# A change to a kernel

A Trainium2 kernel in raw Bass. Each change is traced through the code before it is run; then its result is given, and at the end why.

## The inputs

The reference program's inputs, by name, type and shape:

~~~text
x: float32 [6250, 64]
src: int32 [200000]
dst: int32 [200000]
edge_attr_5: float32 [200000, 5]
L0_gnn_lin_w: float32 [64, 192]
L0_gnn_att_src: float32 [3, 64]
L0_gnn_att_dst: float32 [3, 64]
L0_gnn_lin_edge_w: float32 [5, 192]
L0_gnn_att_edge: float32 [3, 64]
L0_gnn_gat_bias: float32 [192]
L0_gnn_w1: float32 [192, 64]
L0_gnn_b1: float32 [64]
L0_gnn_ln1_g: float32 [64]
L0_gnn_ln1_b: float32 [64]
L0_gnn_w2: float32 [64, 64]
L0_gnn_b2: float32 [64]
L0_gnn_ln2_g: float32 [64]
L0_gnn_ln2_b: float32 [64]
L2_gnn_W1: float32 [128, 64]
L2_gnn_b1: float32 [64]
L2_gnn_W2: float32 [64, 64]
L2_gnn_b2: float32 [64]
L3_gnn_fc_weight: float32 [64, 64]
~~~

## The kernel

This version passes the check below. Parts that the changes do not touch are left out, as marked.

~~~python
from contextlib import ExitStack
import concourse.bass as bass
from concourse import mybir
F32, BF16, I32 = mybir.dt.float32, mybir.dt.bfloat16, mybir.dt.int32
ALU, ACT, AX = mybir.AluOpType, mybir.ActivationFunctionType, mybir.AxisListType
P = 128
N, E, D = 6250, 200000, 64
HEADS, EDIM = 3, 5
SLOPE, EPS = 0.2, 1e-5
BIG = 1e38
STREAMS, PER = 2, 4
U = STREAMS * PER
BUFS = 4
# ... lines 14 to 17 left out
ROWP = 98
ROWT = TILES // ROWP
ROWE = ROWT * P
# ... lines 21 to 25 left out
KEEP, RESET, END, KINDS = 0, 1, 2, 3
# ... lines 27 to 29 left out
TW = D + HEADS + 1
# ... lines 31 to 39 left out
        self.logit = s.sb("logit", [P, TILES, HEADS])
# ... lines 41 to 54 left out
        self.logit = s.sb("logit", [P, NB, WW])
# ... lines 56 to 58 left out
        self.ident = s.sb("ident", [P, P])
def loop_steps(eng, body, skew):
    first = max(1, -(-skew // BUFS))
    for step in range(first * BUFS):
        body(step // BUFS, step % BUFS)
    with eng.Fori(first, LOOPS) as k:
        for j in range(BUFS):
            body(k, j)
    for step in range(CHUNKS, CHUNKS + skew):
        body(step // BUFS, step % BUFS)
def stage(k, j, skew):
    rounds, b = divmod(j - skew, BUFS)
    k = k + rounds if rounds else k
    c = k * BUFS + b
    if isinstance(k, int) and not 0 <= c < CHUNKS:
        return None
    return c, k, b
def upto(c, back=0, layer=0):
    return layer * CHUNKS + c + (BUFS + 1 - back)
# ... lines 78 to 80 left out
def gather_pass(pool, rows, index, table, width, index_ready, rows_in, layer=0):
    def step(k, j):
        c, k, b = stage(k, j, 0)
        pool.wait_ge(index_ready, layer * CHUNKS + c + 1)
        pool.nop(nofuse=True)
# ... lines 86 to 104 left out
def linker(eng, sem):
    count = [0]
    def link(ins):
        count[0] += 1
        ins.then_inc(sem, 1)
# ... lines 110 to 127 left out
def phase_flags(nc, m, d):
    with ExitStack() as ctx:
# ... lines 130 to 132 left out
        flags = s.sb("flags", [ROWP, KINDS, ROWE], BF16)
# ... lines 134 to 138 left out
        def _(sp):
# ... lines 140 to 142 left out
            for kind in range(KINDS):
                sp.wait_ge(flags_ready, kind + 1)
                sp.dma_start(d["flags"][kind, :].rearrange("(p e) -> p e", p=ROWP), flags[:, kind, :]).then_inc(stored, 16)
# ... lines 146 to 164 left out
        def _(dve):
# ... lines 166 to 174 left out
            nc.vector.tensor_scalar(flags[:, KEEP, :], prev[:, :], 0.0, None, ALU.is_equal).then_inc(flags_ready, 1)
            nc.vector.tensor_scalar(flags[:, RESET, :], prev[:, :], -BIG, None, ALU.mult).then_inc(flags_ready, 1)
            nc.vector.tensor_scalar(flags[:, END, :], nxt[:, :], -BIG, None, ALU.mult).then_inc(flags_ready, 1)
def phase_search(nc, m, d):
    with ExitStack() as ctx:
# ... lines 180 to 192 left out
        def _(sp):
            sp.dma_start(firsts[:, :], d["group_first"].unsqueeze(0).broadcast_to([P, GROUPS])).then_inc(loaded, 16)
            sp.dma_start(cross_i[:, :], d["dst_rows"][1 + HALF * P:2 + HALF * P].unsqueeze(0).broadcast_to([P, 1])).then_inc(loaded, 16)
            sp.dma_start(shared16[:, :], d["flags"][KEEP, HALF * P:HALF * P + 1].unsqueeze(0).broadcast_to([P, 1])).then_inc(loaded, 16)
# ... lines 197 to 263 left out
def phase_table(nc, m, d, edge):
    with ExitStack() as ctx:
# ... lines 266 to 285 left out
        def _(sp):
# ... lines 287 to 289 left out
            sp.dma_start(att[:, 0, :], d["att_src"].rearrange("h c -> (h c)").unsqueeze(0).broadcast_to([D, HEADS * D])).then_inc(weights_in, 16)
            sp.dma_start(att[:, 1, :], d["att_dst"].rearrange("h c -> (h c)").unsqueeze(0).broadcast_to([D, HEADS * D])).then_inc(weights_in, 16)
            sp.dma_start(edge_w[:, :, :].rearrange("p a b -> p (a b)"), d["lin_edge_w"].rearrange("h c -> (h c)").unsqueeze(0).broadcast_to([P, EDIM * HEADS * D])).then_inc(weights_in, 16)
            sp.dma_start(att_e[:, :], d["att_edge"].rearrange("h c -> (h c)").unsqueeze(0).broadcast_to([P, HEADS * D])).then_inc(weights_in, 16)
# ... lines 294 to 306 left out
        def _(pe):
            pe.wait_ge(h_ready, 1)
            pe.wait_ge(folded_ready, 1)
            for b in range(NB + 1):
                if b < NB:
                    if b >= 2:
                        pe.wait_ge(taken, b - 1)
                    nc.tensor.transpose(ps_t[:, b % 2, 0:P], m.h[:, b, :], m.ident[:, :]).then_inc(transposed, 1)
# ... lines 315 to 319 left out
        def _(dve):
# ... lines 321 to 323 left out
            for a in range(2):
                link(nc.vector.tensor_tensor(prod[:, :], lin_w[:, :], att[:, a, :], ALU.mult))
                ins = nc.vector.tensor_reduce(out=folded[:, a * HEADS:(a + 1) * HEADS], in_=prod[:, :].rearrange("p (h c) -> p h c", h=HEADS), axis=AX.X, op=ALU.add)
                if a == 0:
                    link(ins)
                else:
                    ins.then_inc(folded_ready, 1)
# ... lines 331 to 346 left out
            nc.vector.tensor_copy(table[:, :, D:D + HEADS], m.logit[:, :, 0:HEADS]).then_inc(table_ready, 1)
def phase_dest(nc, m, d, edge):
    with ExitStack() as ctx:
# ... lines 350 to 357 left out
        logit = s.sb("logit", [P, ROWT, ROWP])
# ... lines 359 to 361 left out
        ps_z = s.ps("ps_z", [ROWP, ROWE])
        ps_w = s.ps("ps_w", [P, ROWT, P])
        value_ready, node_out, scattered, keep_in, loaded, first_in, entry_in = (s.sem(n) for n in ("value_ready", "node_out", "scattered", "keep_in", "loaded", "first_in", "entry_in"))
        logit_ready, logit_t, logit_taken, spread_ready, spread_t, joined = (s.sem(n) for n in ("logit_ready", "logit_t", "logit_taken", "spread_ready", "spread_t", "joined"))
        tail_ready, tail_out, carry_ready, carry_out, sums_ready, stored, gathered, chain = (s.sem(n) for n in ("tail_ready", "tail_out", "carry_ready", "carry_out", "sums_ready", "stored", "gathered", "chain"))
        A = ROWT // PER
        by_row = lambda a, hd: edge.logit[:, :, hd].rearrange("p (k a s i) -> p a i s k", a=A, s=STREAMS, i=PER)[:, a]
        split = lambda t, a: t.rearrange("p (a i) (s k) -> p a i s k", a=A, s=STREAMS)[:, a]
# ... lines 370 to 372 left out
        def _(sp):
            sp.dma_start(first_dst[:, :], d["dst_rows"][1:1 + ROWS].rearrange("(p e) -> p e", p=ROWP)[:, 0:2]).then_inc(first_in, 16)
            sp.dma_start(keep[:, :], d["flags"][KEEP, :].rearrange("(p e) -> p e", p=ROWP)).then_inc(keep_in, 16)
# ... lines 376 to 395 left out
        def _(act):
            for hd in range(HEADS):
                if hd >= 1:
                    act.wait_ge(logit_t, hd)
                for a in range(A):
                    nc.scalar.copy(split(logit[:, :, :], a), by_row(a, hd)).then_inc(logit_ready, 1)
                act.wait_ge(logit_t, hd + 1)
                nc.scalar.copy(logit_r[:, hd, :], ps_z[:, :]).then_inc(logit_taken, 1)
        @block.tensor
        def _(pe):
            for hd in range(HEADS):
                pe.wait_ge(logit_ready, (hd + 1) * A)
                if hd >= 1:
                    pe.wait_ge(logit_taken, hd)
                for t in range(ROWT):
                    last = nc.tensor.transpose(ps_z[:, t * P:(t + 1) * P], logit[:, t, :], m.ident[:, :])
                last.then_inc(logit_t, 1)
            pe.wait_ge(tail_ready, 2)
            pe.wait_ge(logit_taken, HEADS)
            nc.tensor.matmul(ps_z[0:HEADS, 0:ROWP], tail[:, :], m.ident[0:ROWP, 0:ROWP], start=True, stop=True)
            nc.tensor.matmul(ps_z[0:HEADS, P:P + ROWP], whole[:, 0:1].broadcast_to([ROWP, HEADS]), m.ident[0:ROWP, 0:ROWP], start=True, stop=True).then_inc(tail_out, 1)
            pe.wait_ge(carry_ready, 1)
            nc.tensor.matmul(ps_z[:, 512:512 + HEADS], carry_t[:, 0:ROWP], m.ident[0:HEADS, 0:HEADS], start=True, stop=True).then_inc(carry_out, 1)
            for hd in range(HEADS):
# ... lines 420 to 422 left out
                for t in range(ROWT):
                    last = nc.tensor.transpose(ps_w[:, t, 0:ROWP], spread[:, hd % 2, t * P:(t + 1) * P], m.ident[0:ROWP, 0:ROWP])
                last.then_inc(spread_t, 1)
        @block.vector
        def _(dve):
            link = linker(dve, chain)
            link(nc.vector.memset(value[:, :, :], 0.0))
            nc.vector.tensor_copy(value[:, :, 0:HEADS], m.logit[:, :, HEADS:WW]).then_inc(value_ready, 1)
# ... lines 431 to 439 left out
            link(nc.vector.tensor_copy(tail_t[:, :], ps_z[0:HEADS, 0:ROWP]))
            link(nc.vector.tensor_copy(whole_t[:, :], ps_z[0:HEADS, P:P + ROWP]))
            nc.vector.tensor_tensor_scan(carry_t[:, 1:ROWP + 1], whole_t[:, :], tail_t[:, :], 0.0, ALU.mult, ALU.add).then_inc(carry_ready, 1)
            dve.wait_ge(carry_out, 1)
            link(nc.vector.tensor_copy(carry[:, :], ps_z[:, 512:512 + HEADS]))
# ... lines 445 to 456 left out
def phase_gat(nc, m, d, edge):
    with ExitStack() as ctx:
        s = Scope(nc, ctx, "ga")
        SH = STREAMS * HEADS
        rows = s.sb("rows", [P, BUFS, U * TW])
        index = s.sb("index", [P, BUFS, U], I32)
        keep = s.sb("keep", [P, BUFS, PER * P], BF16)
        flags = s.sb("flags", [SH, BUFS, KINDS, PER * P], BF16)
        total = s.sb("total", [P, 2, PER, SH])
        logit = s.sb("logit", [P, BUFS, PER, SH])
        running = s.sb("running", [SH, 2, PER * P])
        top = s.sb("top", [SH, 2, PER * P])
        fall = s.sb("fall", [SH, BUFS, 1])
        factor = s.sb("factor", [SH, BUFS, 1])
        arg = s.sb("arg", [P, 2, PER, SH])
        weight = s.sb("weight", [P, BUFS, PER, SH])
        top_e = s.sb("top_e", [P, BUFS, PER * SH])
        scaled = s.sb("scaled", [P, 2, HEADS, U * D])
        factor_w = s.sb("factor_w", [P, 2, HEADS])
        entry = s.sb("entry", [P, 2, HEADS])
        entry_d = s.sb("entry_d", [SH, 2, 1])
        run = s.sb("run", [P, 2, HEADS, PER * P])
        run_d = s.sb("run_d", [SH, 2, PER * P])
        back = s.sb("back", [P, BUFS, U, SW])
        pick = s.sb("pick", [SH, HEADS, P])
        zeros = s.sb("zeros", [P, U * D])
        ps_z = s.ps("ps_z", [SH, PER * P])
        ps_t = s.ps("ps_t", [P, 512])
        ps_r = s.ps("ps_r", [P, 2, PER * P])
        ps_d = s.ps("ps_d", [SH, PER * P])
        ps_b = s.ps("ps_b", [P, 2, PER * P])
        ps_e = s.ps("ps_e", [P, 512])
        names = ("index_ready", "logit_ready", "logit_t", "running_ready", "top_ready", "fall_ready", "factor_ready", "top_t", "factor_t", "arg_ready", "weight_ready", "top_taken")
        index_ready, logit_ready, logit_t, running_ready, top_ready, fall_ready, factor_ready, top_t, factor_t, arg_ready, weight_ready, top_taken = (s.sem(n) for n in names)
        names = ("scaled_ready", "rows_t", "weight_t", "entry_ready", "run_ready", "run_d_ready", "back_t", "back_d_t", "back_ready", "back_d_ready", "total_ready", "factor_in", "pick_ready", "zeroed", "cleared", "chain")
        scaled_ready, rows_t, weight_t, entry_ready, run_ready, run_d_ready, back_t, back_d_t, back_ready, back_d_ready, total_ready, factor_in, pick_ready, zeroed, cleared, chain = (s.sem(n) for n in names)
        rows_in, keep_in, flags_in, stored = ([s.sem(f"{n}{b}") for b in range(BUFS)] for n in ("rows_in", "keep_in", "flags_in", "stored"))
        last = PER * P - 1
        def items(c, hd, back=0):
            return c * HEADS + (HEADS * BUFS + hd + 1 - back)
        block = ctx.enter_context(nc.Block())
        @block.gpsimd
        def _(pool):
            gather_pass(pool, rows, index, d["table0"], TW, index_ready, rows_in)
        @block.sync
        def _(sp):
            sp.wait_ge(zeroed, 1)
            def step(k, j):
                if now := stage(k, j, 0):
                    c, r, b = now
                    sp.wait_ge(run_d_ready, upto(c, BUFS))
                    sp.nop(nofuse=True)
                    load_flags(sp, keep, d, KEEP, c, b, keep_in)
# ... lines 510 to 522 stand in the diff
        @block.scalar
        def _(act):
            for b in range(BUFS):
                act.sem_inc(stored[b], 16)
            act.sem_inc(factor_ready, BUFS)
            act.sem_inc(weight_ready, BUFS)
            act.sem_inc(back_ready, HEADS * BUFS)
            act.sem_inc(back_d_ready, BUFS)
            def step(k, j):
                if now := stage(k, j, 0):
# ... lines 533 to 549 stand in the diff
                        act.wait_ge(back_t, items(c, hd))
                        nc.scalar.copy(back[:, b, :, hd * D:(hd + 1) * D], ps_b[:, (b * HEADS + hd) % 2, :].rearrange("p (u w) -> p u w", w=D)).then_inc(back_ready, 1)
                    act.wait_ge(top_taken, upto(c))
# ... lines 553 to 559 stand in the diff
                pe.sem_inc(sem, BUFS)
            pe.sem_inc(rows_t, HEADS * BUFS)
# ... lines 562 to 574 stand in the diff
                    pe.wait_ge(top_taken, upto(c, 1))
                    pe.nop(nofuse=True)
                    for i in range(PER):
                        ins = nc.tensor.transpose(ps_t[:, i * SH:(i + 1) * SH], top[:, b % 2, i * P:(i + 1) * P], m.ident[0:SH, 0:SH])
                    ins.then_inc(top_t, 1)
                    pe.wait_ge(factor_ready, upto(c))
# ... lines 581 to 586 stand in the diff
                        pe.wait_ge(scaled_ready, items(c, hd))
                        pe.wait_ge(run_ready, items(c, hd, 2))
                        to_channels(nc, ps_r[:, (b * HEADS + hd) % 2, :], scaled[:, b % 2, hd, :], m.ident[:, :]).then_inc(rows_t, 1)
                    pe.wait_ge(weight_ready, upto(c))
                    pe.wait_ge(run_d_ready, upto(c, 1))
# ... lines 592 to 609 stand in the diff
            link = linker(dve, chain)
            nc.vector.memset(zeros[:, :], 0.0).then_inc(zeroed, 1)
            for hd in range(HEADS):
                for st in range(STREAMS):
                    link(nc.vector.tensor_copy(pick[:, hd, st * D:(st + 1) * D], m.ident[0:SH, st * HEADS + hd:st * HEADS + hd + 1].broadcast_to([SH, D])))
            dve.sem_inc(pick_ready, 1)
            link(nc.vector.memset(back[:, :, :, HEADS * D:SW], 0.0))
            link(nc.vector.memset(running[:, 1, last:last + 1], -BIG))
            link(nc.vector.memset(run[:, 1, :, last:last + 1], 0.0))
            link(nc.vector.memset(run_d[:, 1, last:last + 1], 0.0))
            for sem in (logit_ready, running_ready, top_ready, fall_ready, arg_ready, factor_in, top_taken, entry_ready, run_d_ready):
                dve.sem_inc(sem, BUFS)
# ... lines 622 to 641 stand in the diff
                    dve.wait_ge(run_ready, items(c, -1))
                    dve.wait_ge(run_d_ready, upto(c, 1))
                    dve.wait_ge(factor_in, upto(c))
                    nc.vector.tensor_tensor(entry[:, b % 2, :], run[:, (b + 1) % 2, :, last], factor_w[:, b % 2, :], ALU.mult)
                    nc.vector.tensor_tensor(entry_d[:, b % 2, :], run_d[:, (b + 1) % 2, last:last + 1], factor[:, b, :], ALU.mult).then_inc(entry_ready, 1)
                    dve.wait_ge(entry_ready, upto(c))
                    for hd in range(HEADS):
                        dve.wait_ge(rows_t, items(c, hd))
                        dve.wait_ge(back_t, items(c, hd, 2 * HEADS))
                        nc.vector.tensor_tensor_scan(run[:, b % 2, hd, :], keep[:, b, :], ps_r[:, (b * HEADS + hd) % 2, :],
                                                     entry[:, b % 2, hd:hd + 1], ALU.mult, ALU.add).then_inc(run_ready, 1)
                    dve.wait_ge(weight_t, upto(c))
# ... lines 654 to 659 stand in the diff
                    dve.wait_ge(weight_ready, upto(c, 2))
                    nc.vector.tensor_tensor(arg[:, b % 2, :, :], logit[:, b, :, :], ps_t[:, 0:U * HEADS].rearrange("p (i a) -> p i a", i=PER), ALU.subtract).then_inc(arg_ready, 1)
                    dve.wait_ge(entry_ready, upto(c, 2))
                    nc.vector.tensor_copy(factor_w[:, b % 2, :], ps_t[:, U * HEADS:U * HEADS + HEADS]).then_inc(factor_in, 1)
                    dve.wait_ge(back_d_ready, upto(c, BUFS))
                    nc.vector.tensor_copy(top_e[:, b, :], ps_t[:, 0:U * HEADS]).then_inc(top_taken, 1)
                if now := stage(k, j, 0):
                    c, r, b = now
                    dve.wait_ge(rows_in[b], (r + 1) * (16 * U))
                    dve.wait_ge(logit_t, upto(c, BUFS))
                    dve.wait_ge(arg_ready, upto(c, BUFS))
                    for st in range(STREAMS):
                        ins = nc.vector.tensor_tensor(total[:, b % 2, :, st * HEADS:(st + 1) * HEADS],
                                                      rows[:, b, :].rearrange("p (s i w) -> p s i w", s=STREAMS, i=PER)[:, st, :, D:D + HEADS],
                                                      edge.logit[:, bass.ds(c * U + st * PER, PER), :], ALU.add)
# ... lines 675 to 689 stand in the diff
        s = Scope(nc, ctx, "go")
        t = Norm(s)
        sums = s.sb("sums", [P, NB, SW])
        carried = s.sb("carried", [P, SW])
        den = s.sb("den", [P, NB, HEADS])
        mean, own, top = (s.sb(n, [P, NB, HEADS]) for n in ("mean", "own", "top"))
        fall = s.sb("fall", [P, 3, NB, HEADS])
        weighed = s.sb("weighed", [P, NB, HEADS])
        norm = s.sb("norm", [P, NB, HEADS * D])
        y = s.sb("y", [P, NB, D])
        z = s.sb("z", [P, NB, D])
        lin_wt = s.sb("lin_wt", [D, HEADS, D])
        split = s.sb("split", [D, 2, 2 * D])
        w1 = s.sb("w1", [D, HEADS, D])
        w1_01, w1_2 = s.sb("w1_01", [P, D]), s.sb("w1_2", [D, D])
        bias_01, bias_2 = s.sb("bias_01", [P, 1]), s.sb("bias_2", [D, 1])
        fold_01, fold_2 = s.sb("fold_01", [P, D]), s.sb("fold_2", [D, D])
        w2 = s.sb("w2", [D, D])
        vec = s.sb("vec", [P, 6, D])
        bias = s.sb("bias", [P, D])
        left = s.sb("left", [P, 2, P])
        right = s.sb("right", [D, 2, P])
        ps_w = s.ps("ps_w", [P, 3, D])
        ps_l, ps_r = s.ps("ps_l", [P, 2, 512]), s.ps("ps_r", [D, 2, 512])
        ps_y = s.ps("ps_y", [P, 2, 512])
        gathered, loaded, padded, folded, fold_taken = (s.sem(n) for n in ("gathered", "loaded", "padded", "folded", "fold_taken"))
        apart = s.sb("apart", [P, NB])
        fall_ready, factor_ready = s.sem("fall_ready"), s.sem("factor_ready")
        sums_ready, block_t, block_taken, done, drained = (s.sem(n) for n in ("sums_ready", "block_t", "block_taken", "done", "drained"))
        var, std, chain, y_ready = (s.sem(n) for n in ("var", "std", "chain", "y_ready"))
# ... lines 720 to 727 left out
        def _(sp):
# ... lines 729 to 732 left out
            sp.dma_start(bias_01[:, :], d["gat_bias"][0:P].unsqueeze(1)).then_inc(loaded, 16)
            sp.dma_start(bias_2[:, :], d["gat_bias"][P:HEADS * D].unsqueeze(1)).then_inc(loaded, 16)
            sp.dma_start(w2[:, :], d["w2"]).then_inc(loaded, 16)
            sp.dma_start(carried[:, :], d["sums_heads"][ENDROW:ENDROW + 1, :].broadcast_to([P, SW])).then_inc(loaded, 16)
            for i, v in enumerate((d["b1"], d["ln1_g"], d["ln1_b"], d["b2"], d["ln2_g"], d["ln2_b"])):
                sp.dma_start(vec[:, i, :], v.unsqueeze(0).broadcast_to([P, D])).then_inc(loaded, 16)
            sp.wait_ge(loaded, 16 * 14)
        @block.tensor
        def _(pe):
# ... lines 742 to 746 left out
            nc.tensor.matmul(ps_w[:, 2, :], bias_01[:, 0:1].broadcast_to([P, P]), w1_01[:, :], start=True, stop=False)
            nc.tensor.matmul(ps_w[:, 2, :], bias_2[:, 0:1].broadcast_to([D, P]), w1_2[:, :], start=False, stop=True).then_inc(folded, 1)
            pe.wait_ge(fold_taken, 2)
            pe.wait_ge(sums_ready, 1)
            for b in range(NB + 1):
                if b < NB:
                    if b >= 2:
                        pe.wait_ge(block_taken, 2 * (b - 1))
                    nc.tensor.transpose(ps_l[:, b % 2, 0:P], norm[:, b, 0:2 * D], m.ident[:, :])
                    nc.tensor.transpose(ps_r[:, b % 2, 0:P], norm[:, b, 2 * D:HEADS * D], m.ident[:, :]).then_inc(block_t, 1)
# ... lines 757 to 765 left out
            for b in range(NB + 1):
                if b < NB:
                    pe.wait_ge(block_taken, 2 * NB + max(b - 1, 0))
                    nc.tensor.transpose(ps_r[:, b % 2, 0:P], y[:, b, :], m.ident[:, :]).then_inc(block_t, 1)
# ... lines 770 to 777 left out
        def _(act):
            act.wait_ge(fall_ready, 1)
            nc.scalar.activation(fall[:, :, :, :], fall[:, :, :, :], ACT.Exp).then_inc(factor_ready, 1)
            for b in range(NB):
# ... lines 782 to 785 left out
                nc.scalar.copy(right[:, b % 2, :], ps_r[:, b % 2, 0:P]).then_inc(block_taken, 1)
            root(nc, act, t, var, std, 1)
            for b in range(NB):
                act.wait_ge(block_t, NB + b + 1)
                act.wait_ge(done, NB + max(b - 1, 0))
                nc.scalar.copy(right[:, b % 2, :], ps_r[:, b % 2, 0:P]).then_inc(block_taken, 1)
# ... lines 792 to 794 left out
        def _(dve):
# ... lines 796 to 807 left out
            link(nc.vector.tensor_tensor(own[:, :, :], m.logit[:, :, 0:HEADS], mean[:, :, :], ALU.add))
            link(nc.vector.tensor_tensor(own[:, :, :], own[:, :, :], m.logit[:, :, HEADS:WW], ALU.add))
            link(nc.vector.scalar_tensor_tensor(fall[:, 2], own[:, :, :], SLOPE, own[:, :, :], ALU.mult, ALU.max))
            for part, (there, value) in enumerate(((m.join, carried[:, HEADS * D + HEADS:HEADS * D + 2 * HEADS].unsqueeze(1).broadcast_to([P, NB, HEADS])),
                                                   (m.has, sums[:, :, HEADS * D + HEADS:HEADS * D + 2 * HEADS]))):
                link(nc.vector.tensor_scalar(apart[:, :], there[:, :], 1.0, BIG, ALU.subtract, ALU.mult))
                link(nc.vector.tensor_tensor(fall[:, part], bcast(apart[:, :], HEADS), value, ALU.add))
            link(nc.vector.tensor_tensor(top[:, :, :], fall[:, 0], fall[:, 1], ALU.max))
            link(nc.vector.tensor_tensor(top[:, :, :], top[:, :, :], fall[:, 2], ALU.max))
            for part in range(3):
                link(nc.vector.tensor_tensor(fall[:, part], fall[:, part], top[:, :, :], ALU.subtract))
            dve.sem_inc(fall_ready, 1)
            dve.wait_ge(factor_ready, 1)
            link(nc.vector.tensor_tensor(den[:, :, :], fall[:, 0], carried[:, HEADS * D:HEADS * D + HEADS].unsqueeze(1).broadcast_to([P, NB, HEADS]), ALU.mult))
            link(nc.vector.tensor_tensor(weighed[:, :, :], fall[:, 1], sums[:, :, HEADS * D:HEADS * D + HEADS], ALU.mult))
            link(nc.vector.tensor_tensor(den[:, :, :], den[:, :, :], weighed[:, :, :], ALU.add))
            link(nc.vector.tensor_tensor(den[:, :, :], den[:, :, :], fall[:, 2], ALU.add))
            link(nc.vector.reciprocal(den[:, :, :], den[:, :, :]))
            for part in range(3):
                link(nc.vector.tensor_tensor(fall[:, part], fall[:, part], den[:, :, :], ALU.mult))
            for hd in range(HEADS):
                part, out = sums_h[:, :, hd, :], norm[:, :, hd * D:(hd + 1) * D]
                link(nc.vector.tensor_tensor(part, part, bcast(fall[:, 1, :, hd], D), ALU.mult))
                link(nc.vector.tensor_tensor(z[:, :, :], bcast(fall[:, 0, :, hd], D), carried[:, hd * D:(hd + 1) * D].unsqueeze(1).broadcast_to([P, NB, D]), ALU.mult))
                link(nc.vector.tensor_tensor(part, part, z[:, :, :], ALU.add))
                link(nc.vector.tensor_tensor(z[:, :, :], m.h[:, :, :], bcast(fall[:, 2, :, hd], D), ALU.mult))
                ins = nc.vector.tensor_tensor(out, part, z[:, :, :], ALU.add)
                if hd < HEADS - 1:
                    link(ins)
                else:
                    ins.then_inc(sums_ready, 1)
# ... lines 839 to 865 left out
def scatter_starts(nc, pool, m, d, rows, scattered):
    for b in range(NB):
        pool.indirect_dma_start(d["filled"], bass.IndirectOffsetOnAxis(m.start_row[:, b:b + 1], 0), rows[:, b, :], None).then_inc(scattered, 16)
def repeat_start(nc, sp, m, d, scattered, border_out):
    sp.wait_ge(scattered, 16 * NB)
    sp.nop(nofuse=True)
# ... lines 872 to 874 left out
def load_flags(sp, flags, d, kinds, c, b, flags_in):
    for st in range(STREAMS):
        sp.dma_start(flags[st * D:(st + 1) * D, b], flags_row(d["flags"], kinds, c, st, D)).then_inc(flags_in[b], 16)
def to_channels(nc, out, rows, ident):
    for i in range(PER):
        last = nc.tensor.transpose(out[:, i * P:(i + 1) * P], rows[:, i * P:(i + 1) * P], ident)
    return last
def slot(u):
    return u % PER * STREAMS + u // PER
def gather_rows(pool, rows, index, table, index_ready, rows_in, layer=0):
    def step(k, j):
        c, k, b = stage(k, j, 0)
        pool.wait_ge(index_ready, layer * CHUNKS + c + 1)
        pool.nop(nofuse=True)
# ... lines 889 to 892 left out
def phase_light(nc, m, d):
    with ExitStack() as ctx:
        s = Scope(nc, ctx, "li")
        rows = s.sb("rows", [P, BUFS, U * D])
        index = s.sb("index", [P, BUFS, U], I32)
        keep = s.sb("keep", [P, BUFS, PER * P], BF16)
        run = s.sb("run", [P, 2, PER * P])
# ... lines 900 to 903 left out
        ps_r = s.ps("ps_r", [P, 2, PER * P])
        ps_b = s.ps("ps_b", [P, 2, PER * P])
        index_ready, rows_t, run_ready, back_t, back_ready = (s.sem(n) for n in ("index_ready", "rows_t", "run_ready", "back_t", "back_ready"))
# ... lines 907 to 918 left out
        def _(sp):
            sp.dma_start(d["table"].rearrange("(p b) w -> p b w", b=NB), m.h[:, :, :]).then_inc(table_out, 16)
            with sp.Fori(0, LAYERS) as n:
                def step(k, j):
                    if now := stage(k, j, 0):
                        c, r, b = now
                        sp.wait_ge(run_ready, upto(c, BUFS, n))
                        sp.nop(nofuse=True)
                        load_flags(sp, keep, d, 0, c, b, keep_in)
                    if now := stage(k, j, 3):
                        c, r, b = now
                        sp.wait_ge(back_ready, upto(c, 0, n))
# ... lines 931 to 937 left out
                sp.dma_start(carried[:, :], d["sums"][ENDROW:ENDROW + 1, :].broadcast_to([P, D])).then_inc(carried_in, 16)
# ... lines 939 to 942 left out
        def _(act):
            act.sem_inc(back_ready, BUFS)
            for b in range(BUFS):
                act.sem_inc(stored[b], 16)
            with act.Fori(0, LAYERS) as n:
                def step(k, j):
                    if now := stage(k, j, 0):
                        c, r, b = now
                        act.wait_ge(rows_t, upto(c, BUFS, n))
                        nc.scalar.copy(index[:, b, :], m.src[:, bass.ds(c * U, U)]).then_inc(index_ready, 1)
                    if now := stage(k, j, 2):
                        c, r, b = now
                        act.wait_ge(back_t, upto(c, 0, n))
                        act.wait_ge(stored[b], n * (16 * LOOPS) + (r + 1) * 16)
                        nc.scalar.copy(back[:, b, :], ps_b[:, b % 2, :]).then_inc(back_ready, 1)
                loop_steps(act, step, 2)
        @block.tensor
        def _(pe):
            pe.sem_inc(rows_t, BUFS)
            pe.sem_inc(back_t, BUFS)
            with pe.Fori(0, LAYERS) as n:
                def step(k, j):
                    if now := stage(k, j, 0):
                        c, r, b = now
                        pe.wait_ge(rows_in[b], n * (16 * U * LOOPS) + (r + 1) * (16 * U))
                        pe.wait_ge(run_ready, upto(c, 2, n))
                        to_channels(nc, ps_r[:, b % 2, :], rows[:, b, :], m.ident[:, :]).then_inc(rows_t, 1)
                    if now := stage(k, j, 1):
                        c, r, b = now
                        pe.wait_ge(run_ready, upto(c, 0, n))
                        pe.wait_ge(back_ready, upto(c, 2, n))
                        to_channels(nc, ps_b[:, b % 2, :], run[:, b % 2, :], m.ident[:, :]).then_inc(back_t, 1)
                loop_steps(pe, step, 1)
        @block.vector
        def _(dve):
            dve.sem_inc(run_ready, BUFS)
            with dve.Fori(0, LAYERS) as n:
                nc.vector.memset(run[:, 1, PER * P - 1:PER * P], 0.0).then_inc(chain, 1)
                dve.wait_ge(chain, n * 3 + 1)
                def step(k, j):
                    c, r, b = stage(k, j, 0)
                    dve.wait_ge(rows_t, upto(c, 0, n))
                    dve.wait_ge(keep_in[b], n * (16 * STREAMS * LOOPS) + (r + 1) * (16 * STREAMS))
                    dve.wait_ge(back_t, upto(c, 2, n))
                    dve.wait_ge(run_ready, upto(c, 1, n))
                    nc.vector.tensor_tensor_scan(run[:, b % 2, :], keep[:, b, :], ps_r[:, b % 2, :],
                                                 run[:, (b + 1) % 2, PER * P - 1:PER * P], ALU.mult, ALU.add).then_inc(run_ready, 1)
# ... lines 990 to 992 left out
                join_sum(nc, lambda ins, i: (ins.then_inc(chain, 1), dve.wait_ge(chain, n * 3 + (i + 2))), m, node, carried, wide[:, :, :])
# ... lines 994 to 999 left out
def phase_edge_tables(nc, m, d):
    with ExitStack() as ctx:
# ... lines 1002 to 1015 left out
        def _(sp):
            sp.dma_start(w[:, :, :], d["w1e"].rearrange("(a i) o -> i a o", a=2)).then_inc(loaded, 16)
            sp.dma_start(b1[:, :], d["b1e"].unsqueeze(0).broadcast_to([P, D])).then_inc(loaded, 16)
# ... lines 1019 to 1036 left out
        def _(pe):
            pe.wait_ge(h_ready, 1)
            pe.wait_ge(w_ready, 1)
            for b in range(NB + 1):
                if b < NB:
                    if b >= 2:
                        pe.wait_ge(taken, b - 1)
                    nc.tensor.transpose(ps_t[:, b % 2, 0:P], m.h[:, b, :], m.ident[:, :]).then_inc(transposed, 1)
# ... lines 1045 to 1052 left out
        def _(dve):
            link = linker(dve, chain)
            dve.wait_ge(loaded, 32)
            nc.vector.tensor_tensor(w[:, 0, :], w[:, 0, :], w[:, 1, :], ALU.subtract).then_inc(w_ready, 1)
# ... lines 1057 to 1064 left out
class Pass:
    def __init__(self, s):
        self.rows = s.sb("rows", [P, BUFS, U * D])
        self.index = s.sb("index", [P, BUFS, U], I32)
        self.fill = s.sb("fill", [P, BUFS, U * D])
        self.flags = s.sb("flags", [P, BUFS, 2, PER * P], BF16)
        self.dest = s.sb("dest", [P, 2, PER * P])
        self.run = s.sb("run", [P, 2, PER * P])
        self.back = s.sb("back", [P, BUFS, U * D])
        self.ps_r, self.ps_f, self.ps_m, self.ps_b = (s.ps(n, [P, 2, PER * P]) for n in ("ps_r", "ps_f", "ps_m", "ps_b"))
        self.rows_in, self.fill_in, self.flags_in, self.stored = ([s.sem(f"{n}{b}") for b in range(BUFS)] for n in ("rows_in", "fill_in", "flags_in", "stored"))
        self.index_ready, self.both_t, self.dest_ready, self.run_ready = (s.sem(n) for n in ("index_ready", "both_t", "dest_ready", "run_ready"))
        self.back_t, self.back_ready, self.message = (s.sem(n) for n in ("back_t", "back_ready", "message"))
def pass_sync(sp, d, w):
    def step(k, j):
        if now := stage(k, j, 0):
# ... lines 1081 to 1084 left out
            sp.wait_ge(w.run_ready, upto(c, BUFS))
# ... lines 1086 to 1095 left out
def pass_scalar(nc, act, m, w, middle):
# ... lines 1097 to 1099 left out
    def step(k, j):
# ... lines 1101 to 1112 left out
def pass_tensor(nc, pe, m, w, free, middle):
# ... lines 1114 to 1116 left out
    def step(k, j):
# ... lines 1118 to 1140 left out
def phase_edge_max(nc, m, d):
    with ExitStack() as ctx:
# ... lines 1143 to 1177 left out
        def _(dve):
# ... lines 1179 to 1184 left out
            def step(k, j):
# ... lines 1186 to 1238 left out
def phase_dot(nc, m, d):
    with ExitStack() as ctx:
# ... lines 1241 to 1244 left out
        scaled = s.sb("scaled", [P, 2, PER * P])
        ones = s.sb("ones", [P, P])
        source_ready, prod_ready, scaled_ready, ones_ready, chain = (s.sem(n) for n in ("source_ready", "prod_ready", "scaled_ready", "ones_ready", "chain"))
# ... lines 1248 to 1275 left out
        def _(dve):
# ... lines 1277 to 1286 left out
            def step(k, j):
# ... lines 1288 to 1422 left out
~~~

## The check

Each version is built for the chip and then run in the instruction-level simulator with its race detector on. The run must end, and the outputs must be finite and agree with the reference within bounds. A version can fail by a data race, a semaphore race, a deadlock, NaN or inf, wrong values, a read of memory that it has not written, or a refusal by the build. The simulator fills memory that was never written with NaN and refuses most reads of bytes that still belong to an earlier tile.

## Change 1, to the kernel above

~~~diff
--- before.py
+++ after.py
@@ -510,13 +510,13 @@
                     for st in range(STREAMS):
                         sp.dma_start(flags[st * HEADS:(st + 1) * HEADS, b], flags_row(d["flags"], slice(0, KINDS), c, st, HEADS)).then_inc(flags_in[b], 16)
                     sp.dma_start(d["filled"][bass.ds(c * (P * U), P * U), :].rearrange("(p u) w -> p (u w)", u=U), zeros[:, :]).then_inc(cleared, 16)
-                if now := stage(k, j, 6):
+                if now := stage(k, j, 5):
                     c, r, b = now
                     sp.wait_ge(back_d_ready, upto(c))
                     sp.nop(nofuse=True)
                     sp.dma_start(d["sums_heads"][bass.ds(c * (P * U), P * U), :].rearrange("(p u) w -> p (u w)", u=U),
                                  back[:, b].rearrange("p u w -> p (u w)")).then_inc(stored[b], 16)
-            loop_steps(sp, step, 6)
+            loop_steps(sp, step, 5)
             for b in range(BUFS):
                 sp.wait_ge(stored[b], 16 * (LOOPS + 1))
             sp.wait_ge(cleared, 16 * CHUNKS)
@@ -533,17 +533,7 @@
                     c, r, b = now
                     act.wait_ge(scaled_ready, items(c, HEADS - 1, HEADS * BUFS))
                     nc.scalar.copy(index[:, b, :], m.src[:, bass.ds(c * U, U)]).then_inc(index_ready, 1)
-                if now := stage(k, j, 1):
-                    c, r, b = now
-                    act.wait_ge(fall_ready, upto(c))
-                    act.wait_ge(entry_ready, upto(c, BUFS))
-                    nc.scalar.activation(factor[:, b, :], fall[:, b, :], ACT.Exp).then_inc(factor_ready, 1)
-                if now := stage(k, j, 2):
-                    c, r, b = now
-                    act.wait_ge(arg_ready, upto(c))
-                    act.wait_ge(weight_t, upto(c, BUFS))
-                    nc.scalar.activation(weight[:, b, :, :], arg[:, b % 2, :, :], ACT.Exp).then_inc(weight_ready, 1)
-                if now := stage(k, j, 5):
+                if now := stage(k, j, 4):
                     c, r, b = now
                     act.wait_ge(stored[b], (r + 1) * 16)
                     for hd in range(HEADS):
@@ -553,7 +543,17 @@
                     nc.scalar.copy(back[:, b, :, HEADS * D + HEADS:HEADS * D + 2 * HEADS], top_e[:, b, :].rearrange("p (u w) -> p u w", w=HEADS))
                     act.wait_ge(back_d_t, upto(c))
                     nc.scalar.copy(back[:, b, :, HEADS * D:HEADS * D + HEADS], ps_e[:, 0:U * HEADS].rearrange("p (u w) -> p u w", w=HEADS)).then_inc(back_d_ready, 1)
-            loop_steps(act, step, 5)
+                if now := stage(k, j, 1):
+                    c, r, b = now
+                    act.wait_ge(fall_ready, upto(c))
+                    act.wait_ge(entry_ready, upto(c, BUFS))
+                    nc.scalar.activation(factor[:, b, :], fall[:, b, :], ACT.Exp).then_inc(factor_ready, 1)
+                if now := stage(k, j, 2):
+                    c, r, b = now
+                    act.wait_ge(arg_ready, upto(c))
+                    act.wait_ge(weight_t, upto(c, BUFS))
+                    nc.scalar.activation(weight[:, b, :, :], arg[:, b % 2, :, :], ACT.Exp).then_inc(weight_ready, 1)
+            loop_steps(act, step, 4)
         @block.tensor
         def _(pe):
             for sem in (logit_t, top_t, factor_t, weight_t, back_d_t):
@@ -562,13 +562,18 @@
             pe.sem_inc(back_t, HEADS * BUFS)
             pe.wait_ge(pick_ready, 1)
             def step(k, j):
-                if now := stage(k, j, 0):
-                    c, r, b = now
-                    pe.wait_ge(logit_ready, upto(c))
-                    pe.wait_ge(running_ready, upto(c, 1))
+                if now := stage(k, j, 4):
+                    c, r, b = now
+                    for hd in range(HEADS):
+                        pe.wait_ge(run_ready, items(c, hd))
+                        pe.wait_ge(back_ready, items(c, hd, 2))
+                        to_channels(nc, ps_b[:, (b * HEADS + hd) % 2, :], run[:, b % 2, hd, :], m.ident[:, :]).then_inc(back_t, 1)
+                    pe.wait_ge(run_d_ready, upto(c))
+                    pe.wait_ge(back_d_ready, upto(c, 1))
+                    pe.nop(nofuse=True)
                     for i in range(PER):
-                        ins = nc.tensor.transpose(ps_z[:, i * P:(i + 1) * P], logit[:, b, i, :], m.ident[:, :])
-                    ins.then_inc(logit_t, 1)
+                        ins = nc.tensor.transpose(ps_e[:, i * SH:(i + 1) * SH], run_d[:, b % 2, i * P:(i + 1) * P], m.ident[0:SH, 0:SH])
+                    ins.then_inc(back_d_t, 1)
                 if now := stage(k, j, 1):
                     c, r, b = now
                     pe.wait_ge(top_ready, upto(c))
@@ -581,6 +586,13 @@
                     for hd in range(HEADS):
                         ins = nc.tensor.matmul(ps_t[:, U * HEADS + hd:U * HEADS + hd + 1], pick[:, hd, :], factor[:, b, :], start=True, stop=True)
                     ins.then_inc(factor_t, 1)
+                if now := stage(k, j, 0):
+                    c, r, b = now
+                    pe.wait_ge(logit_ready, upto(c))
+                    pe.wait_ge(running_ready, upto(c, 1))
+                    for i in range(PER):
+                        ins = nc.tensor.transpose(ps_z[:, i * P:(i + 1) * P], logit[:, b, i, :], m.ident[:, :])
+                    ins.then_inc(logit_t, 1)
                 if now := stage(k, j, 3):
                     c, r, b = now
                     for hd in range(HEADS):
@@ -592,18 +604,6 @@
                     for i in range(PER):
                         ins = nc.tensor.transpose(ps_d[:, i * P:(i + 1) * P], weight[:, b, i, :], m.ident[:, :])
                     ins.then_inc(weight_t, 1)
-                if now := stage(k, j, 4):
-                    c, r, b = now
-                    for hd in range(HEADS):
-                        pe.wait_ge(run_ready, items(c, hd))
-                        pe.wait_ge(back_ready, items(c, hd, 2))
-                        to_channels(nc, ps_b[:, (b * HEADS + hd) % 2, :], run[:, b % 2, hd, :], m.ident[:, :]).then_inc(back_t, 1)
-                    pe.wait_ge(run_d_ready, upto(c))
-                    pe.wait_ge(back_d_ready, upto(c, 1))
-                    pe.nop(nofuse=True)
-                    for i in range(PER):
-                        ins = nc.tensor.transpose(ps_e[:, i * SH:(i + 1) * SH], run_d[:, b % 2, i * P:(i + 1) * P], m.ident[0:SH, 0:SH])
-                    ins.then_inc(back_d_t, 1)
             loop_steps(pe, step, 4)
         @block.vector
         def _(dve):
@@ -622,20 +622,15 @@
             dve.sem_inc(scaled_ready, HEADS * BUFS)
             dve.sem_inc(run_ready, HEADS * BUFS)
             def step(k, j):
-                if now := stage(k, j, 1):
-                    c, r, b = now
-                    dve.wait_ge(logit_t, upto(c))
-                    dve.wait_ge(flags_in[b], (r + 1) * (16 * STREAMS))
-                    dve.wait_ge(running_ready, upto(c, 1))
-                    nc.vector.tensor_tensor_scan(running[:, b % 2, :], flags[:, b, RESET, :], ps_z[:, :],
-                                                 running[:, (b + 1) % 2, last:last + 1], ALU.add, ALU.max).then_inc(running_ready, 1)
-                    dve.wait_ge(running_ready, upto(c))
-                    dve.wait_ge(top_t, upto(c, 2))
-                    nc.vector.tensor_tensor_scan(top[:, b % 2, ::-1], flags[:, b, END, ::-1], running[:, b % 2, ::-1],
-                                                 -BIG, ALU.add, ALU.max).then_inc(top_ready, 1)
-                    dve.wait_ge(top_ready, upto(c))
-                    dve.wait_ge(factor_ready, upto(c, BUFS))
-                    nc.vector.tensor_scalar(fall[:, b, :], running[:, (b + 1) % 2, last:last + 1], top[:, b % 2, 0:1], 0.0, ALU.subtract, ALU.min).then_inc(fall_ready, 1)
+                if now := stage(k, j, 3):
+                    c, r, b = now
+                    dve.wait_ge(weight_ready, upto(c))
+                    for hd in range(HEADS):
+                        dve.wait_ge(rows_t, items(c, hd, 2 * HEADS))
+                        nc.vector.tensor_tensor(scaled[:, b % 2, hd, :].rearrange("p (i s w) -> p i s w", i=PER, s=STREAMS),
+                                                rows[:, b, :].rearrange("p (s i w) -> p i s w", s=STREAMS, i=PER)[:, :, :, 0:D],
+                                                weight[:, b, :, :].rearrange("p i (s a) -> p i s a", s=STREAMS)[:, :, :, hd].unsqueeze(3).broadcast_to([P, PER, STREAMS, D]),
+                                                ALU.mult).then_inc(scaled_ready, 1)
                 if now := stage(k, j, 4):
                     c, r, b = now
                     dve.wait_ge(keep_in[b], (r + 1) * (16 * STREAMS))
@@ -654,6 +649,20 @@
                     dve.wait_ge(back_d_t, upto(c, 2))
                     nc.vector.tensor_tensor_scan(run_d[:, b % 2, :], flags[:, b, KEEP, :], ps_d[:, :],
                                                  entry_d[:, b % 2, :], ALU.mult, ALU.add).then_inc(run_d_ready, 1)
+                if now := stage(k, j, 1):
+                    c, r, b = now
+                    dve.wait_ge(logit_t, upto(c))
+                    dve.wait_ge(flags_in[b], (r + 1) * (16 * STREAMS))
+                    dve.wait_ge(running_ready, upto(c, 1))
+                    nc.vector.tensor_tensor_scan(running[:, b % 2, :], flags[:, b, RESET, :], ps_z[:, :],
+                                                 running[:, (b + 1) % 2, last:last + 1], ALU.add, ALU.max).then_inc(running_ready, 1)
+                    dve.wait_ge(running_ready, upto(c))
+                    dve.wait_ge(top_t, upto(c, 2))
+                    nc.vector.tensor_tensor_scan(top[:, b % 2, ::-1], flags[:, b, END, ::-1], running[:, b % 2, ::-1],
+                                                 -BIG, ALU.add, ALU.max).then_inc(top_ready, 1)
+                    dve.wait_ge(top_ready, upto(c))
+                    dve.wait_ge(factor_ready, upto(c, BUFS))
+                    nc.vector.tensor_scalar(fall[:, b, :], running[:, (b + 1) % 2, last:last + 1], top[:, b % 2, 0:1], 0.0, ALU.subtract, ALU.min).then_inc(fall_ready, 1)
                 if now := stage(k, j, 2):
                     c, r, b = now
                     dve.wait_ge(factor_t, upto(c))
@@ -675,15 +684,6 @@
                     ins.then_inc(total_ready, 1)
                     dve.wait_ge(total_ready, c + 1)
                     nc.vector.scalar_tensor_tensor(logit[:, b, :, :], total[:, b % 2, :, :], SLOPE, total[:, b % 2, :, :], ALU.mult, ALU.max).then_inc(logit_ready, 1)
-                if now := stage(k, j, 3):
-                    c, r, b = now
-                    dve.wait_ge(weight_ready, upto(c))
-                    for hd in range(HEADS):
-                        dve.wait_ge(rows_t, items(c, hd, 2 * HEADS))
-                        nc.vector.tensor_tensor(scaled[:, b % 2, hd, :].rearrange("p (i s w) -> p i s w", i=PER, s=STREAMS),
-                                                rows[:, b, :].rearrange("p (s i w) -> p i s w", s=STREAMS, i=PER)[:, :, :, 0:D],
-                                                weight[:, b, :, :].rearrange("p i (s a) -> p i s a", s=STREAMS)[:, :, :, hd].unsqueeze(3).broadcast_to([P, PER, STREAMS, D]),
-                                                ALU.mult).then_inc(scaled_ready, 1)
             loop_steps(dve, step, 4)
 def phase_gat_out(nc, m, d):
     with ExitStack() as ctx:
~~~

### Trace

1. The hunks in order.
- Sync: the `sums_heads` store moves from stage 6 to 5, and the skew from 6 to 5 (`back`, `stored`).
- Scalar: the `back` block moves from stage 5 to 4 and ahead of stages 1 and 2; skew 4 (`ps_b`, `ps_e`, `top_e`, `factor`, `weight`).
- Tensor: order 0,1,3,4 becomes 4,1,0,3 (`ps_b`, `ps_e`, `ps_t`, `ps_z`, `ps_r`, `ps_d`).
- Vector: order 1,4,2,0,3 becomes 3,4,1,2,0 (`scaled`, `run`, `running`, `top`, `arg`, `total`).

Below, D, P, A and S name vector, tensor, scalar and sync; D4(c) is stage 4 for chunk c, and T is the step.

2. Loop bounds. For skew 4, `first`=1: steps 0..3 are peeled, and `k`=1, `j`=0 gives `divmod(-4,4)`=(-1,0), so chunk 0. Peeled stage 4 gives c=-4..-1, all None. The tail CHUNKS..CHUNKS+3 reaches chunk CHUNKS-1. For sync, skew 5 gives `first`=2; the loop starts at T=8 with chunk 3, and chunks 0..2 fall in T=5..7. The tail ends at CHUNKS+4, the last store. No chunk is lost or doubled.

3. Vector step T. D3(T-3) waits `weight_ready`, A2(T-3), scalar step T-1; `rows_t` with back 6 is P3(T-5). D4(T-4) waits `factor_in`, D2(T-4), two steps earlier; `rows_t` and `weight_t` are P3(T-4), tensor step T-1; `back_t` back 6 is P4(T-6). D1(T-1) waits P0(T-1) and P1(T-3). D2(T-2) waits P1(T-2), A2(T-4), A4(T-6), and `entry_ready, upto(c, 2)`, D4(T-4), which stands before D2 in the same step. D0(T) waits the gather of T, released by A0(T), which waits D3(T-4) from step T-1.

4. Tensor step T: can P4 in front block? P4(T-4) waits D4(T-4). D4(T-4) needs P3(T-4), in tensor step T-1. But P3(c) for hd=2 waits `items(c, 2, 2)` = 3c+13: with 12 preset, that is D4(c) head 0. So tensor step T-1 cannot end before vector step T reaches D4(T-4). In front of that stands only D3(T-3), needing A2(T-3) and P3(T-5). A2(T-3) in scalar step T-1 stands behind A4(T-5), which needs P4(T-5), the first item of tensor step T-1. P0(T-1) and P1(T-2) precede P3(T-4) and need D0(T-1), D1(T-2), D2(T-3), A1(T-2), all of step T-1. No cycle.

5. Scalar: A4(T-4) now precedes A1(T-1), and P1(T-1) waits `factor_ready` from A1(T-1). A4(T-4) needs `back_t` and `back_d_t` from P4(T-4), which now stands before P1(T-1). P4 head 2 waits `back_ready` of head 0 of its own chunk, A4 item 0, which needs only P4 item 0 and `stored`. `back_d_ready, upto(c, 1)` is A4(T-5). Closed.

6. Numbers at T=4: D3(1), D4(0), D1(3), D2(2), D0(4). D4(0) waits `run_ready` 12, the preset, and `rows_t` 13. P3(0) head 0 ran at tensor T=3 with `run_ready` needing 11; head 2 needs 13, set by D4(0) head 0. P4(0) waits `run_ready` 13, `back_ready` 11; head 2 needs 13. A4(0) waits `stored[0]` 16, preset. The order advances. At the end T=CHUNKS+3 holds D4, P4, A4 of the last chunk; P3 of it, at CHUNKS+2, is released by D4 head 0.

7. Does the earlier store break `back`? S5(c) waits `back_d_ready, upto(c)`, raised by the last scalar copy of the chunk; the Trainium skill's PSUM page states strict FIFO queues for ScalarE. A4(c+4) waits `stored[b]` at (r+1)*16, where only the preset and full earlier stores count. S0(T) waits D4(T-4), and S5(T-5) waits A4(T-5), neither of which needs flags of T.

8. Buffers. `ps_z`: P0(c) waits D1(c-1). `ps_t`: P1(c) waits `top_taken` of c-1, raised after all three reads by D2. `ps_r`, `ps_b`: (3b+hd)%2 runs on past b=3 (11 odd, then 0), guarded two items back. `ps_d`: `run_d_ready` back 1. `ps_e`: `back_d_ready` back 1. Each is closed by a wait, not by block position.

9. Same-engine reuse on vector. `factor_w`: D2(c) waits `entry_ready` of c-2. `entry` read after write: `dve.wait_ge(entry_ready, upto(c))`. `logit` read in D2(c): D1(c) earlier waited `logit_t`, behind `logit_ready`. `total[b % 2]`: D1(c-1) still precedes D0(c), its `logit_t` covering `logit_ready` of c-1. `running` slot read by `fall` of c-1: P1(c-1) now precedes P0(c) and waited A1(c-1), hence `fall_ready`; D1(c) waits P0(c). `scaled` waits P3(c-2); `weight[b]` is rewritten after `weight_t` of c-4, and P3 had waited `scaled_ready`.

10. Other refills: `factor[b]` waits `entry_ready` of c-4; `top_e[b]` waits `back_d_ready` of c-4; `rows[b]` follows all of D3(c-4); `keep` and `flags` follow `run_d_ready` of c-4, with `top_ready` of that chunk already waited by vector. Each semaphore keeps its producers and its count.

11. No operand, tile or shape changes. The riskiest access is P4 at the head of the tensor step, reading `run[:, b % 2, hd, :]`; `pe.wait_ge(run_ready, items(c, hd))` orders it, and D3 then D4 at the head of the vector step feed it. The forecast is that the version passes.

Verdict before the run: it passes the check (chance of passing: 92 in 100).

### Result

The version passed the check.

## Why change 1 passed

A near version deadlocked:

~~~text
DeadlockException: Deadlock detected!
simulate(): machine quiescent with 14 timeline(s) still parked — deadlock:
  Core 0: DVE waits for ACT, ACT waits for PE, PE waits for DVE.
  The program has branches, so an instruction said to be still to come may never run.
  Core 0: DVE is stuck at I-9570 (FusedRegOps, just before kernel.py:630): ga_weight_ready (Sem110) is 6 and must be >= 7. ACT I-2158 (Activation, kernel.py:555) would add 1, but comes 13 instructions after I-2130, where ACT is stuck; 5 more instructions would add to it.
[cut]
~~~

From that version to this one:

~~~diff
--- before.py
+++ after.py
@@ -563,15 +563,4 @@
             pe.wait_ge(pick_ready, 1)
             def step(k, j):
-                if now := stage(k, j, 3):
-                    c, r, b = now
-                    for hd in range(HEADS):
-                        pe.wait_ge(scaled_ready, items(c, hd))
-                        pe.wait_ge(run_ready, items(c, hd, 2))
-                        to_channels(nc, ps_r[:, (b * HEADS + hd) % 2, :], scaled[:, b % 2, hd, :], m.ident[:, :]).then_inc(rows_t, 1)
-                    pe.wait_ge(weight_ready, upto(c))
-                    pe.wait_ge(run_d_ready, upto(c, 1))
-                    for i in range(PER):
-                        ins = nc.tensor.transpose(ps_d[:, i * P:(i + 1) * P], weight[:, b, i, :], m.ident[:, :])
-                    ins.then_inc(weight_t, 1)
                 if now := stage(k, j, 4):
                     c, r, b = now
@@ -605,4 +594,15 @@
                         ins = nc.tensor.transpose(ps_z[:, i * P:(i + 1) * P], logit[:, b, i, :], m.ident[:, :])
                     ins.then_inc(logit_t, 1)
+                if now := stage(k, j, 3):
+                    c, r, b = now
+                    for hd in range(HEADS):
+                        pe.wait_ge(scaled_ready, items(c, hd))
+                        pe.wait_ge(run_ready, items(c, hd, 2))
+                        to_channels(nc, ps_r[:, (b * HEADS + hd) % 2, :], scaled[:, b % 2, hd, :], m.ident[:, :]).then_inc(rows_t, 1)
+                    pe.wait_ge(weight_ready, upto(c))
+                    pe.wait_ge(run_d_ready, upto(c, 1))
+                    for i in range(PER):
+                        ins = nc.tensor.transpose(ps_d[:, i * P:(i + 1) * P], weight[:, b, i, :], m.ident[:, :])
+                    ins.then_inc(weight_t, 1)
             loop_steps(pe, step, 4)
         @block.vector
~~~

The weakest point is the third head of tensor stage 3. `pe.wait_ge(run_ready, items(c, hd, 2))` with hd=2 asks for 3c+13, which only head 0 of vector stage 4 of the same chunk supplies, one vector step later. Vector stage 3 of the next chunk now stands before that.

In the near version tensor stage 3 came first. Vector is stuck with `ga_weight_ready` at 6, needing 7. Since `upto(c)` is c+5, this is stage 3 of chunk 2, waiting for the weight activation of chunk 2. On scalar that activation stands behind the `back` block of chunk 0, likely stuck at `act.wait_ge(back_t, items(c, hd))`. Its transposes are tensor stage 4 of chunk 0, behind tensor stage 3 of chunk 1. That stage's third head needs `run_ready` 16, from vector stage 4 of chunk 1, which follows the stuck vector stage. The ring DVE, ACT, PE matches the message; the exact PE and ACT waits are inferred.

Here tensor stage 4, `to_channels(nc, ps_b[...], run[...], ...)`, opens the step. It releases the scalar `back` block, then the weight activation, then vector stages 3 and 4, and last tensor stage 3. The deciding rule comes from the code: each engine's block runs its waits in program order.

On a chip. No chip run of this version is shown, and a pass in the simulator leaves that open.

The trace in hindsight. The forecast was right. Step 4 decided it: it found that `P3(c) for hd=2 waits items(c, 2, 2)` = 3c+13 makes a tensor step depend on the following vector step, then followed that through scalar to "P4(T-5), the first item of tensor step T-1", the very position the near version lacks. Step 5 closed the scalar side. The pass settles the deadlock doubts of steps 3 to 6, and in the simulator also the buffer reuse of steps 7 to 10. Some steps lean in part on left-out lines: step 2 takes it that `CHUNKS` is `LOOPS` times `BUFS`, and steps 3 and 10 take it that the rest of `gather_pass` fills `rows` and raises `rows_in` only after its `index_ready` wait.

To carry over. When stages of a software pipeline are reordered within a step on several engines, find each wait met only by a later step of another engine, and check that everything that later step needs up to the increment waited for is issued before the wait on the waiting engine.
